# A change to a kernel

A Trainium2 kernel in raw Bass. Each change is traced through the code before it is run; then its result is given, and at the end why.

## The inputs

The reference program's inputs, by name, type and shape:

~~~text
x: float32 [8, 128, 256]
ctx_2048: float32 [8, 128, 256]
L0_attn_norm_w: float32 [256]
L0_attn_wq: float32 [2048, 256]
L0_attn_wk: float32 [2048, 256]
L0_attn_wv: float32 [2048, 256]
L0_attn_wo: float32 [256, 2048]
L0_attn_qA: float32 [16, 256]
L0_attn_qB: float32 [2048, 16]
L0_attn_kA: float32 [16, 256]
L0_attn_kB: float32 [2048, 16]
L0_attn_vA: float32 [16, 256]
L0_attn_vB: float32 [2048, 16]
L0_attn_oA: float32 [16, 2048]
L0_attn_oB: float32 [256, 16]
L0_xattn_time_decay: float32 [256]
L0_xattn_time_first: float32 [256]
L0_ffn_gate_cp: float32 [2033]
L0_ffn_up_cp: float32 [2033]
L0_ffn_down_cp: float32 [2033]
~~~

## The kernel

This version passes the check below. Parts that the changes do not touch are left out, as marked.

~~~python
from contextlib import ExitStack
import concourse.bass as bass
from concourse import mybir
F32 = mybir.dt.float32
F32R = mybir.dt.float32r
BF16 = mybir.dt.bfloat16
I32 = mybir.dt.int32
ALU = mybir.AluOpType
ACT = mybir.ActivationFunctionType
AX = mybir.AxisListType
P = 128
B, T, D = 8, 128, 256
H, DH = 16, 128
RANK = 16
WINDOW = 64
INTER = 1024
PAIRS = H // 2
GROUPS = 2
GB = B // GROUPS
GT = GB * T
DC = D // P
UNITS = PAIRS * GROUPS * 2
IB = INTER // P
CHUNK = 256
COLUMNS = D * INTER // P
RMS_EPS = 1e-6
LN_EPS = 1e-5
LORA_SCALE = 1.0 / RANK
NO_STATE = -1e38
FORGET = -2e38
MASKED = -3e38
RING = 4
BLK_Q0, BLK_K0, BLK_LV = 0, 1, 2
BLK_Q1, BLK_K1, BLK_V0 = 3, 4, 5
BLK_Q2, BLK_K2, BLK_LWO, BLK_GEN = 7, 8, 9, 10
BLK_LQK0, BLK_Q3, BLK_K3, BLK_V1, BLK_LQK1 = 13, 14, 15, 16, 18
PAIR_BLOCKS = 19
FIRST_BLOCKS = 6
BLK_Q = [BLK_Q0, BLK_Q1, BLK_Q2, BLK_Q3]
BLK_K = [BLK_K0, BLK_K1, BLK_K2, BLK_K3]
MID = {BLK_Q0: 0, BLK_K0: 1, BLK_Q1: 2, BLK_K1: 3, BLK_Q2: 4, BLK_K2: 5, BLK_GEN: 6, BLK_GEN + 1: 7,
       BLK_GEN + 2: 8, BLK_Q3: 9, BLK_K3: 10}
PAIR_MIDS = 11
CHUNKS = GROUPS * DC
FIRST_MIDS = 4
def block_at(p, k):
    if isinstance(p, int) and p == PAIRS - 1 and k > BLK_LQK0:
        k -= 1
    return FIRST_BLOCKS + PAIR_BLOCKS * p + k
def mid_at(p, k):
    return FIRST_MIDS + PAIR_MIDS * p + MID[k]
def bank_user_before(p, k):
    if k >= RING:
        return block_at(p, k - RING)
    if isinstance(p, int) and p == 0:
        return [0, 4, 5, 3][k]
    return block_at(p - 1, {0: BLK_V1, 1: BLK_V1 + 1, 2: BLK_LQK1, 3: BLK_K3}[k])
def wait_for(engine, sem, count):
    if isinstance(count, int) and count <= 0:
        return
    engine.wait_ge(sem, count)
def decoder_layer(nc, x, ctx_t, small, consts, lora_a, lora_b, w_qkv, w_o, knots, spline, piece, out):
    with ExitStack() as stack:
        def sb(name, shape, dt=F32):
            return stack.enter_context(nc.sbuf_tensor(name, shape, dt))
        def ps(name):
            return stack.enter_context(nc.psum_tensor(name, [P, 512], F32))
        def sem(name):
            return stack.enter_context(nc.semaphore(name))
# ... lines 70 to 87 left out
        w_sum = sb("w_sum", [P, 2, 512])
        wqk = [[sb(f"wqk{hh}_{part}", [P, 4, P], F32R) for part in ("hi", "lo")] for hh in range(2)]
        wv = [sb(f"wv_{part}", [P, DC, 2 * DH], F32R) for part in ("hi", "lo")]
        wo = [sb(f"wo_{part}", [P, 2, D], F32R) for part in ("hi", "lo")]
# ... lines 92 to 150 left out
        la_hi_ready, la_ready = sem("la_hi_ready"), sem("la_ready")
        blk_full, blk_mid, blk_free = sem("blk_full"), sem("blk_mid"), sem("blk_free")
        lb_hi_ready, lb_ready = sem("lb_hi_ready"), sem("lb_ready")
        w_hi_ready, w_ready = sem("w_hi_ready"), sem("w_ready")
        coef_made, coef_hi_ready, coef_ready = sem("coef_made"), sem("coef_hi_ready"), sem("coef_ready")
        piece_due = sem("piece_due")
        fw_hi_ready, fw_ready = sem("fw_hi_ready"), sem("fw_ready")
        turned_ready, q_ready, k_ready = sem("turned_ready"), sem("q_ready"), sem("k_ready")
        scores_ready, max_ready, exp_ready = sem("scores_ready"), sem("max_ready"), sem("exp_ready")
        inv_ready, prob_ready = sem("inv_ready"), sem("prob_ready")
# ... lines 161 to 182 left out
        def weight_views(w, p, part):
            if w < 2:
                dst = fw[w][part][:, bass.ds(CHUNK * p, CHUNK)].rearrange("p (h i) -> p h i", h=DC)
                return dst, made[:, w, :].rearrange("p (i h) -> p h i", h=DC)
            per = CHUNK // IB
            dst = fw[w][part][:, :].rearrange("p (i h) -> p i h", i=IB)[:, :, bass.ds(per * p, per)]
            return dst, made[:, w, :].rearrange("p (h i) -> p i h", i=IB)
        block = stack.enter_context(nc.Block())
        @block.sync
        def _(sp):
            def three_times(dst, src):
                for n in range(3):
                    ins = sp.dma_start(dst[32 * n:32 * n + 32], src)
                    yield ins
            def load_lora_b(e):
                for ins in three_times(lb_raw, lora_b[bass.ds(e, 1), :, :].rearrange("a r n -> (a r) n")):
                    ins.then_inc(got_lb, 16)
            def load_w(p):
                sp.dma_start(w_raw[:, :, :].rearrange("p k n -> p (k n)"),
                             w_qkv[bass.ds(p, 1), :, :].rearrange("a p n -> (a p) n")).then_inc(got_w, 16)
            def load_wo(p):
                sp.dma_start(wo_raw[:, :], w_o[bass.ds(p, 1), :, :].rearrange("a p n -> (a p) n")
                             ).then_inc(got_wo, 16)
            def load_spline(p):
                sp.dma_start(knot_rows[:, :], knots[bass.ds(p, 1), :, :].rearrange("a p n -> (a p) n")
                             ).then_inc(got_knots, 16)
                for n in range(3):
                    sp.dma_start(spline_tab[32 * n:32 * n + 32, :, :].rearrange("p k n -> p (k n)"),
                                 spline[bass.ds(p, 1), :, :].rearrange("a p n -> (a p) n")).then_inc(got_tab, 16)
            def load_piece(p):
                sp.dma_start(second[:, :], piece[bass.ds(p, 1), :, :].rearrange("a p n -> (a p) n")
                             ).then_inc(got_second, 16)
# ... lines 215 to 227 left out
            with sp.Fori(0, PAIRS - 1) as i:
                sp.wait_ge(blk_free, block_at(i, BLK_LV) + 1)
                load_w(i + 1)
                sp.wait_ge(coef_made, i + 1)
                load_spline(i + 1)
                sp.wait_ge(lb_ready, i + 2)
                load_lora_b(i + 2)
                sp.wait_ge(blk_free, block_at(i, BLK_LWO) + 1)
                load_wo(i + 1)
                sp.wait_ge(blk_free, block_at(i, BLK_GEN + 2) + 1)
                load_piece(i + 1)
            out_view = out.rearrange("b t d -> t b d")
# ... lines 240 to 244 left out
        def _(pe):
            def product(dst, lhs, rhs, first, last):
                (lh, ll), (rh, rl) = lhs, rhs
                pe.matmul(dst, lh, rh, start=first, stop=False, skip_group_check=True)
                pe.matmul(dst, lh, rl, start=False, stop=False, skip_group_check=True)
                return pe.matmul(dst, ll, rh, start=False, stop=last, skip_group_check=True)
            def bank_for(p, k):
                wait_for(pe, blk_free, bank_user_before(p, k) + 1)
                return ring[k % RING]
            def lora_qk(p, hh, k):
                bank = bank_for(p, k)
                for m in range(2):
                    for dc in range(DC):
                        n = 2 * m + dc
                        mm = pe.matmul(bank[:, P * n:P * n + P], la[:, m, P * dc:P * dc + P],
                                       lb[:, P * hh:P * hh + P], start=True, stop=True)
                mm.then_inc(blk_full, 1)
            def lora_v(p):
                bank = bank_for(p, BLK_LV)
                for dc in range(DC):
                    mm = pe.matmul(bank[:, 256 * dc:256 * dc + 256], la[:, 2, P * dc:P * dc + P],
                                   lb[:, 256:512], start=True, stop=True)
                mm.then_inc(blk_full, 1)
            def lora_o(p):
                wait_for(pe, lb_ready, p + 2)
                bank = bank_for(p, BLK_LWO)
                for hh in range(2):
                    mm = pe.matmul(bank[:, 256 * hh:256 * hh + 256], lb[:, 512 + P * hh:512 + P * hh + P],
                                   la[:, 3, :], start=True, stop=True)
                mm.then_inc(blk_full, 1)
            def project(p, c, m):
                g, hh = c // 2, c % 2
                wait_for(pe, w_ready, 4 * p + 1 + hh)
                bank = bank_for(p, (BLK_Q, BLK_K)[m][c])
                cols = slice(GT * g, GT * g + GT)
                for dc in range(DC):
                    w = [wqk[hh][part][:, 2 * m + dc, :] for part in range(2)]
                    mm = product(bank[:, :], w, (xt_hi[:, dc, cols], xt_lo[:, dc, cols]), dc == 0, dc == DC - 1)
                mm.then_inc(blk_full, 1)
            def values(p, g):
                wait_for(pe, w_ready, 4 * p + 3)
                for j in range(2):
                    bank = bank_for(p, (BLK_V0, BLK_V1)[g] + j)
                    for n in range(2):
                        b = GB * g + 2 * j + n
                        for dc in range(DC):
                            xs = [t[:, dc, T * b:T * b + T] for t in (xt_hi, xt_lo)]
                            mm = product(bank[:, 256 * n:256 * n + 256], xs, [wv[part][:, dc, :] for part in range(2)],
                                         dc == 0, dc == DC - 1)
                    mm.then_inc(blk_full, 1)
            def spline_weights(p, w):
                wait_for(pe, coef_ready, p + 1)
                bank = bank_for(p, BLK_GEN + w)
                pe.matmul(bank[:, :], phi[0:96, w, :], coef_hi[:, :, :].rearrange("p a n -> p (a n)"),
                          start=True, stop=False)
                pe.matmul(bank[:, :], phi[0:96, w, :], coef_lo[:, :, :].rearrange("p a n -> p (a n)"),
                          start=False, stop=True).then_inc(blk_full, 1)
            def scores(u, par):
                wait_for(pe, q_ready, u + 1)
                wait_for(pe, k_ready, u + 1)
                wait_for(pe, exp_ready, u)
                pe.matmul(s_bank[:, :], ident_b[:, :], mask_b[:, :].unsqueeze(1).to_broadcast([P, GB, T]),
                          start=True, stop=False)
                for b in range(GB):
                    mm = pe.matmul(s_bank[:, T * b:T * b + T], q_t[par][:, b, :], k_t[par][:, b, :],
                                   start=False, stop=b == GB - 1)
                mm.then_inc(scores_ready, 1)
            def turn_probs(u, par):
                wait_for(pe, prob_ready, u + 1)
                wait_for(pe, ot_ready, u)
                for b in range(GB):
                    mm = pe.transpose(to_bank[:, T * b:T * b + T], prob[par][:, b, :], ident)
                mm.then_inc(pt_full, 1)
            def probs_v(u, p, c):
                g, hh = c // 2, c % 2
                wait_for(pe, pt_ready, u + 1)
                wait_for(pe, blk_free, block_at(p, (BLK_V0, BLK_V1)[g] + 1) + 1)
                for b in range(GB):
                    mm = pe.matmul(to_bank[:, T * b:T * b + T], v_now[g][:, b, DH * hh:DH * hh + DH], pt[:, b, :],
                                   start=True, stop=True)
                mm.then_inc(ot_full, 1)
            def out_project(u, p, c):
                g, hh = c // 2, c % 2
                wait_for(pe, ot_ready, u + 1)
                if hh == 0:
                    wait_for(pe, w_ready, 4 * p + 4)
                    wait_for(pe, acc_added, 1 + 4 * p + 2 * g)
                for b in range(GB):
                    o = (ot_hi[:, b, :], ot_lo[:, b, :])
                    mm = product(wo_bank[b // 2][:, 256 * (b % 2):256 * (b % 2) + 256], o,
                                 [wo[part][:, hh, :] for part in range(2)], hh == 0 and b % 2 == 0, hh == 1)
                mm.then_inc(wo_full, 1)
            def slot(s, p, c):
                static = isinstance(s, int)
                active = not static or s < UNITS
                if c == 3 and (not static or p + 1 < PAIRS):
                    lora_qk(p, 0, BLK_LQK0)
                if active:
                    project(p, c, 0)
                if not static or 0 <= s - 1 < UNITS:
                    scores(s - 1, (c + 1) % 2)
                if active:
                    project(p, c, 1)
                if not static or 0 <= s - 2 < UNITS:
                    turn_probs(s - 2, c % 2)
                if not static or 0 <= s - 3 < UNITS:
                    out_project(s - 3, p - (c < 3), (c + 1) % 4)
                if active:
                    if c == 0:
                        lora_v(p)
                    if c == 1:
                        values(p, 0)
                    if c == 2:
                        lora_o(p)
                        spline_weights(p, 0)
                        spline_weights(p, 1)
                    if c == 3:
                        values(p, 1)
                        if not static or p + 1 < PAIRS:
                            lora_qk(p, 1, BLK_LQK1)
                if not static or 0 <= s - 2 < UNITS:
                    probs_v(s - 2, p - (c < 2), (c + 2) % 4)
                if active and c == 2:
                    spline_weights(p, 2)
            pe.wait_ge(got_cst, 16)
            for n in range(4):
                dc, g = n // 2, n % 2
                for j in range(GB):
                    b = GB * g + j
                    wait_for(pe, x_normed, b + 1)
                    mm = pe.transpose(ring[n][:, T * j:T * j + T], acc[:, b, P * dc:P * dc + P], ident)
                mm.then_inc(blk_full, 1)
            pe.wait_ge(la_ready, 1)
            pe.wait_ge(lb_ready, 1)
            for hh in range(2):
                pe.wait_ge(blk_free, 2 + hh)
                for m in range(2):
                    for dc in range(DC):
                        n = 2 * m + dc
                        mm = pe.matmul(ring[1 + hh][:, P * n:P * n + P], la[:, m, P * dc:P * dc + P],
                                       lb[:, P * hh:P * hh + P], start=True, stop=True)
                mm.then_inc(blk_full, 1)
            pe.wait_ge(blk_free, 4)
            pe.wait_ge(small_cast, 2)
            pe.wait_ge(phi_cast, 1)
            for s in range(4):
                slot(s, 0, s)
            with pe.Fori(1, PAIRS - 1) as pair:
                for c in range(4):
                    slot(4 * pair + c, pair, c)
            for s in range(UNITS - 4, UNITS + 2):
                slot(s, s // 4, s % 4)
            def x1_to_channels(g):
                wait_for(pe, ln_ready, GB * (g + 1))
                wait_for(pe, blk_free, block_at(PAIRS - 1, BLK_V1 + 1) + 1)
                for c in range(DC):
                    for j in range(GB):
                        mm = pe.transpose(x1_bank[g][c][:, T * j:T * j + T],
                                          x_raw[:, GB * g + j, P * c:P * c + P], ident)
                    mm.then_inc(x1t_full, 1)
            def y_to_tokens(g):
                wait_for(pe, y_ready, DC * (g + 1))
                if g == 0:
                    wait_for(pe, exp_ready, UNITS)
                    wait_for(pe, ot_ready, UNITS)
                for j, bank in enumerate((s_bank, to_bank)):
                    for n in range(2):
# ... lines 412 to 415 left out
            def x2_to_features(g):
                wait_for(pe, ln_ready, GB * (2 + g + 1))
                for c, bank in enumerate((s_bank, to_bank)):
                    for j in range(GB):
                        mm = pe.transpose(bank[:, T * j:T * j + T], x_raw[:, GB * g + j, P * c:P * c + P], ident)
                    mm.then_inc(x2t_full, 1)
            def down(g, ib):
# ... lines 423 to 426 left out
                for b in range(GB):
                    a = [part[:, b, :] for part in inner_parts[n % 2]]
                    mm = product(wo_bank[b // 2][:, 256 * (b % 2):256 * (b % 2) + 256], a,
                                 [fw[2][part][:, 256 * ib:256 * ib + 256] for part in range(2)],
                                 ib == 0 and b % 2 == 0, ib == IB - 1)
                mm.then_inc(down_full, 1)
            def ffn(g, after_up, after_down):
# ... lines 434 to 454 left out
            x1_to_channels(0)
            slot(UNITS + 2, PAIRS, 2)
            y_to_tokens(0)
            x1_to_channels(1)
            x2_to_features(0)
            wait_for(pe, fw_ready, 3 * PAIRS)
            ffn(0, {IB - 2: y_to_tokens}, {IB - 2: x2_to_features})
            ffn(1, {}, {})
        @block.scalar
        def _(act):
            copy = nc.scalar.activation
            def halves(p, c, m):
                k = (BLK_Q, BLK_K)[m][c]
                s = 4 * p + c
                wait_for(act, blk_full, block_at(p, k) + 1)
                wait_for(act, (q_ready, k_ready)[m], s)
                bank = ring[k % RING]
                flat = turned[m][:, :, :].rearrange("p b t -> p (b t)")
                copy(flat[0:64, :], bank[64:128, :], ACT.Copy)
                copy(flat[64:128, :], bank[0:64, :], ACT.Copy).then_inc(blk_mid, 1)
            def high_weights(n_parity, dst, free):
                wait_for(act, blk_free, free)
                copy(dst, w_sum[:, n_parity, :], ACT.Copy).then_inc(w_hi_ready, 1)
            def lora_high(e):
                wait_for(act, got_lb, 48 * (e + 1))
                copy(lb[:, :], lb_raw[:, :], ACT.Copy).then_inc(lb_hi_ready, 1)
            def flat3(t):
                return t.rearrange("p a b -> p (a b)")
            def exponentials(u, par):
                wait_for(act, max_ready, u + 1)
                wait_for(act, pt_full, u - 1)
                wait_for(act, inv_ready, u)
                for b in range(GB):
                    ins = copy(prob[par][:, b, :], s_bank[:, T * b:T * b + T], ACT.Exp,
                               bias=neg_max[:, b:b + 1], scale=1.0, accum_out=row_sum[:, b:b + 1])
                ins.then_inc(exp_ready, 1)
            def first_piece(p, w):
                k = BLK_GEN + w
                wait_for(act, blk_full, block_at(p, k) + 1)
                wait_for(act, fw_ready, 3 * p - 2 + w)
                copy(made[:, w, :], ring[k % RING][:, 0:CHUNK], ACT.Copy).then_inc(blk_mid, 1)
            def high_spline(p, w):
                wait_for(act, blk_free, block_at(p, BLK_GEN + w) + 1)
                dst, src = weight_views(w, p, 0)
                copy(dst, src, ACT.Copy).then_inc(fw_hi_ready, 1)
            def high_out(u):
                wait_for(act, ot_full, u + 1)
                wait_for(act, wo_full, u)
                copy(flat3(ot_hi[:, :, :]), to_bank[:, :], ACT.Copy).then_inc(ot_hi_ready, 1)
            def slot(s, p, c):
                static = isinstance(s, int)
                active = not static or s < UNITS
                if active:
                    halves(p, c, 0)
                if c == 3 and (not static or p + 1 < PAIRS):
                    wait_for(act, blk_full, block_at(p, BLK_LQK0) + 1)
                    high_weights(0, flat3(wqk[0][0][:, :, :]), block_at(p, BLK_LQK0) + 1)
                if not static or 0 <= s - 1 < UNITS:
                    exponentials(s - 1, (c + 1) % 2)
                if not static or 0 <= s - 2 < UNITS:
                    wait_for(act, pt_full, s - 1)
                    wait_for(act, ot_full, s - 2)
                    copy(flat3(pt[:, :, :]), to_bank[:, :], ACT.Copy).then_inc(pt_ready, 1)
                if active:
                    halves(p, c, 1)
                if active and c == 0:
                    wait_for(act, blk_full, block_at(p, BLK_LV) + 1)
                    high_weights(0, flat3(wv[0][:, :, :]), block_at(p, BLK_LV) + 1)
                if active and c == 1:
                    wait_for(act, blk_full, block_at(p, BLK_LV) + 1)
                    lora_high(p + 1)
                    wait_for(act, coef_made, p + 1)
                    if not static or p > 0:
                        wait_for(act, blk_full, block_at(p, BLK_GEN + 2) + 1 - PAIR_BLOCKS)
                    copy(flat3(coef_hi[:, :, :]), flat3(coef[:, :, :]), ACT.Copy).then_inc(coef_hi_ready, 1)
                if active and c == 2:
                    wait_for(act, blk_full, block_at(p, BLK_LWO) + 1)
                    wait_for(act, wo_full, 4 * p)
                    high_weights(1, flat3(wo[0][:, :, :]), block_at(p, BLK_LWO) + 1)
                    for w in range(3):
                        first_piece(p, w)
                if not static or 0 <= s - 2 < UNITS:
                    high_out(s - 2)
                if c == 3 and (not static or p + 1 < PAIRS):
                    wait_for(act, blk_full, block_at(p, BLK_LQK1) + 1)
                    high_weights(1, flat3(wqk[1][0][:, :, :]), block_at(p, BLK_LQK1) + 1)
                if active and c == 2:
                    for w in range(3):
                        high_spline(p, w)
            act.dma_start(sm[:, :, :], small).then_inc(got_small, 16)
            act.dma_start(cst[:, :, :], consts).then_inc(got_cst, 16)
            for b in range(B):
                wait_for(act, got_x, 32)
                if b:
                    act.wait_ge(squared, b)
                copy(squares[:, :], x_raw[:, b, :], ACT.Square, accum_out=sum_sq[:, b:b + 1]).then_inc(squared, 1)
            act.wait_ge(got_cst, 16)
            copy(phi[:, :, :], cst[:, 6:9, :], ACT.Copy).then_inc(phi_cast, 1)
            act.wait_ge(got_la, 48)
            copy(la[:, :, :], la_raw[:, :, :], ACT.Copy, scale=LORA_SCALE).then_inc(la_hi_ready, 1)
            lora_high(0)
            act.wait_ge(got_small, 16)
            for n in range(4):
                dc, g = n // 2, n % 2
                act.wait_ge(blk_full, n + 1)
                copy(xt_hi[:, dc, GT * g:GT * g + GT], ring[n][:, :], ACT.Copy, scale=sm[:, 0, dc:dc + 1]
                     ).then_inc(blk_mid, 1)
            copy(decay[:, :], sm[:, 1, :], ACT.Exp).then_inc(decay_exp, 1)
            for hh in range(2):
                act.wait_ge(blk_full, 5 + hh)
                high_weights(hh, flat3(wqk[hh][0][:, :, :]), 5 + hh)
            for s in range(4):
                slot(s, 0, s)
            with act.Fori(1, PAIRS - 1) as pair:
                for c in range(4):
                    slot(4 * pair + c, pair, c)
            for s in range(UNITS - 4, UNITS + 2):
                slot(s, s // 4, s % 4)
            def copy_k(n):
                g, c = n // DC, n % DC
                wait_for(act, x1t_full, n + 1)
                wait_for(act, exts_set, 5)
                wait_for(act, e_new_arg, n - 1)
                wait_for(act, add_k_arg, n - 1)
                copy(k_ext[n % 2][:, :, 1:], x1_bank[g][c][:, :].rearrange("p (b t) -> p b t", b=GB), ACT.Copy
                     ).then_inc(k_copied, 1)
            def exponential(n, buf, argument, ready):
                wait_for(act, argument, n + 1)
                copy(buf, buf, ACT.Exp).then_inc(ready, 1)
            def exp_keep(n):
                exponential(n, keep[:, :, 1:], keep_arg, keep_ready)
            def exp_add_k(n):
                exponential(n, add_k[:, :, 1:], add_k_arg, add_k_ready)
            def exp_old(n):
                exponential(n, e_old[n % 2][:, :, :], e_old_arg, e_old_ready)
            def exp_new(n):
                exponential(n, e_new[n % 2][:, :, :], e_new_arg, e_new_ready)
            def x2_high(g):
                for c, bank in enumerate((s_bank, to_bank)):
                    wait_for(act, x2t_full, DC * g + c + 1)
                    copy(xt_hi[:, c, GT * g:GT * g + GT], bank[:, :], ACT.Copy).then_inc(x2t_hi, 1)
            def ffn(g, between):
                def high(n):
                    wait_for(act, up_used, n + 1)
                    wait_for(act, down_full, n - 1)
                    copy(flat3(inner_parts[n % 2][0][:, :, :]), flat3(gated[n % 2][:, :, :]), ACT.Copy
                         ).then_inc(inner_hi_ready, 1)
                for ib in range(IB):
                    n = IB * g + ib
                    wait_for(act, gate_full, n + 1)
                    wait_for(act, gate_used, n - 1)
                    copy(flat3(th[n % 2]), ring[2 * (n % 2)][:, :], ACT.Tanh, scale=0.5).then_inc(tanh_ready, 1)
                    if ib:
                        high(n - 1)
# ... lines 609 to 629 left out
        def _(dve):
            v = nc.vector
            def flat3(t):
                return t.rearrange("p a b -> p (a b)")
            def flat(t):
                return flat3(t[:, :, :])
            def low(dst, src, high):
                return v.tensor_tensor(dst, src, high.bitcast(F32), ALU.subtract)
            def cosine(p, c, m):
                k = (BLK_Q, BLK_K)[m][c]
                wait_for(dve, blk_mid, mid_at(p, k) + 1)
                wait_for(dve, (q_ready, k_ready)[m], 4 * p + c)
                v.tensor_tensor(straight[m][:, :, :], ring[k % RING][:, :].rearrange("p (b t) -> p b t", b=GB),
                                rope_cos[m].unsqueeze(1).to_broadcast([P, GB, T]), ALU.mult).then_inc(blk_free, 1)
            def sum_weights(n, parity, k, blk, raw, got, count):
                wait_for(dve, blk_full, blk + 1)
                wait_for(dve, got, count)
                wait_for(dve, w_ready, n - 1)
                v.tensor_tensor(w_sum[:, parity, :], ring[k % RING][:, :], raw, ALU.add).then_inc(blk_free, 1)
            def lora_low(e):
                wait_for(dve, lb_hi_ready, e + 1)
                low(lb[32:64, :], lb_raw[32:64, :], lb[32:64, :]).then_inc(lb_ready, 1)
            def add_rotated(u, p, c, m, ready):
                dst = (q_t, k_t)[m][c % 2]
                wait_for(dve, turned_ready, 2 * u + m + 1)
                wait_for(dve, blk_free, block_at(p, (BLK_Q, BLK_K)[m][c]) + 1)
                wait_for(dve, scores_ready, u - 1)
                v.tensor_tensor(dst[:, :, :], straight[m][:, :, :], turned[m][:, :, :], ALU.add).then_inc(ready, 1)
            def add_to_acc(u, p, g):
                wait_for(dve, wo_full, u + 1)
                wait_for(dve, acc_added, 1 + 4 * p)
                for j in range(2):
                    part = acc[:, GB * g + 2 * j:GB * g + 2 * j + 2, :]
                    v.tensor_tensor(flat3(part), wo_bank[j][:, :], flat3(part), ALU.add).then_inc(acc_added, 1)
            def new_values(p, g, j):
                k = (BLK_V0, BLK_V1)[g] + j
                wait_for(dve, blk_full, block_at(p, k) + 1)
                v.tensor_copy(flat3(v_now[g][:, 2 * j:2 * j + 2, :]), ring[k % RING][:, :]).then_inc(blk_free, 1)
            def second_piece(p, w):
                k = BLK_GEN + w
                wait_for(dve, blk_mid, mid_at(p, k) + 1)
                wait_for(dve, got_second, 16 * (p + 1))
                dve.sem_inc(piece_due, 1)
                v.copy_predicated(made[:, w, :], second[:, :], ring[k % RING][:, CHUNK:2 * CHUNK]
                                  ).then_inc(blk_free, 1)
            def low_spline(p, w):
                wait_for(dve, fw_hi_ready, 3 * p + w + 1)
                dst, src = weight_views(w, p, 1)
                low(dst, src, weight_views(w, p, 0)[0]).then_inc(fw_ready, 1)
            def slot(s, p, c):
                static = isinstance(s, int)
                active = not static or s < UNITS
                if c == 3 and (not static or p + 1 < PAIRS):
                    sum_weights(4 * p + 4, 0, BLK_LQK0, block_at(p, BLK_LQK0), w_raw[:, 0, :], got_w, 16 * (p + 2))
                if active and c % 2 == 1 and (not static or s >= 4):
                    add_to_acc(s - 4, p - 1, c // 2)
                if not static or 0 <= s - 1 < UNITS:
                    wait_for(dve, scores_ready, s)
                    wait_for(dve, exp_ready, s - 1)
                    v.tensor_reduce(neg_max[:, :], s_bank[:, :].rearrange("p (b t) -> p b t", b=GB), AX.X, ALU.max,
                                    negate=True).then_inc(max_ready, 1)
                if active:
                    cosine(p, c, 0)
                if not static or 0 <= s - 1 < UNITS:
                    wait_for(dve, exp_ready, s)
                    wait_for(dve, prob_ready, s - 1)
                    v.reciprocal(row_inv[:, :], row_sum[:, :]).then_inc(inv_ready, 1)
                if active:
                    cosine(p, c, 1)
                if static and s >= UNITS and c % 2 == 0:
                    add_to_acc(s - 3, p - 1, (c + 1) % 4 // 2)
                if active:
                    if c in (1, 3):
                        new_values(p, c // 2, 0)
                    add_rotated(s, p, c, 0, q_ready)
                    if c == 0:
                        sum_weights(4 * p + 2, 0, BLK_LV, block_at(p, BLK_LV), w_raw[:, 2, :], got_w, 16 * (p + 1))
                    if c in (1, 3):
                        new_values(p, c // 2, 1)
                    if c == 2:
                        sum_weights(4 * p + 3, 1, BLK_LWO, block_at(p, BLK_LWO), wo_raw[:, :], got_wo, 16 * (p + 1))
                    add_rotated(s, p, c, 1, k_ready)
                    if c == 1:
                        lora_low(p + 1)
                    if c == 2:
                        for w in range(3):
                            second_piece(p, w)
                    if c == 3 and (not static or p + 1 < PAIRS):
                        sum_weights(4 * p + 5, 1, BLK_LQK1, block_at(p, BLK_LQK1), w_raw[:, 1, :], got_w, 16 * (p + 2))
                if static and s == UNITS:
                    dve.wait_ge(acc_added, 1 + 4 * (PAIRS - 1) + 2)
                    norm_stats(0, 0, acc)
                if not static or 0 <= s - 2 < UNITS:
                    wait_for(dve, ot_hi_ready, s - 1)
                    low(flat(ot_lo), to_bank[:, :], flat(ot_hi)).then_inc(ot_ready, 1)
                if active and c == 2:
                    for w in range(3):
                        low_spline(p, w)
            def norm_stats(n, g, src):
                half_at = n % 2
                wait_for(dve, ln_ready, GB * (n - 1))
                for j in range(GB):
                    v.bn_stats(stats[:, half_at, j, :], src[:, GB * g + j, :]).then_inc(stats_step, 1)
                for j in range(GB):
                    wait_for(dve, stats_step, GB * n + j + 1)
                    v.bn_aggr(mean_var[:, half_at, j, :], stats[:, half_at, j, :]).then_inc(stats_ready, 1)
            def norm_apply(n, g, src):
                half_at = n % 2
                wait_for(dve, ln_inv_ready, n + 1)
                wait_for(dve, stats_ready, GB * n + GB)
                for j in range(GB):
                    b = GB * g + j
                    v.tensor_scalar(x_raw[:, b, :], src[:, b, :], mean_var[:, half_at, j, 0:1],
                                    ln_inv[:, half_at, j:j + 1], ALU.subtract, ALU.mult).then_inc(ln_ready, 1)
            dve.wait_ge(la_hi_ready, 1)
            v.scalar_tensor_tensor(la[64:96, :, :], la_raw[64:96, :, :], LORA_SCALE, la[64:96, :, :].bitcast(F32),
                                   ALU.mult, ALU.subtract).then_inc(la_ready, 1)
            lora_low(0)
            for b in range(B):
                wait_for(dve, rms_ready, 1)
                v.tensor_scalar(acc[:, b, :], x_raw[:, b, :], rms_inv[:, b:b + 1], None, ALU.mult).then_inc(x_normed, 1)
            dve.wait_ge(got_cst, 16)
            v.tensor_copy(ident_b[:, :], ident).then_inc(small_cast, 1)
            v.tensor_copy(mask_b[:, :], cst[:, 5, :]).then_inc(small_cast, 1)
            for n in range(4):
                dc, g = n // 2, n % 2
                cols = slice(GT * g, GT * g + GT)
                dve.wait_ge(blk_mid, n + 1)
                v.scalar_tensor_tensor(xt_lo[:, dc, cols], ring[n][:, :], sm[:, 0, dc:dc + 1],
                                       xt_hi[:, dc, cols].bitcast(F32), ALU.mult, ALU.subtract).then_inc(blk_free, 1)
            sum_weights(0, 0, 1, 4, w_raw[:, 0, :], got_w, 16)
            sum_weights(1, 1, 2, 5, w_raw[:, 1, :], got_w, 16)
            dve.wait_ge(blk_full, 4)
            v.tensor_scalar(acc[:, :, :], x_raw[:, :, :], 2.0, None, ALU.mult).then_inc(acc_added, 1)
            for s in range(4):
# ... lines 765 to 780 left out
            for t in (keep, add_k, add_v):
                v.memset(t[:, :, 0:1], 0.0).then_inc(exts_set, 1)
            for s in range(UNITS - 4, UNITS + 1):
                slot(s, s // 4, s % 4)
            def scan_top(n):
                wait_for(dve, k_copied, n + 1)
                wait_for(dve, keep_arg, n)
                wait_for(dve, e_old_arg, n)
                wait_for(dve, add_k_arg, n)
                v.tensor_tensor_scan(flat(top), flat(decay_tab[n % DC]), flat(k_ext[n % 2]), NO_STATE, ALU.add, ALU.max
                                     ).then_inc(top_ready, 1)
            def make_peak(n):
                c = n % DC
                wait_for(dve, top_ready, n + 1)
                wait_for(dve, e_old_arg, n - 1)
                wait_for(dve, e_new_arg, n - 1)
                v.scalar_tensor_tensor(peak[n % 2][:, :, :], k_ext[n % 2][:, :, 1:], sm[:, 2, c:c + 1], top[:, :, 0:T],
                                       ALU.add, ALU.max).then_inc(peak_ready, 1)
            def arg_new(n):
                c = n % DC
                wait_for(dve, peak_ready, n + 1)
                wait_for(dve, new_v_ready, n - 1)
                wait_for(dve, den_ready, n - 1)
                v.scalar_tensor_tensor(e_new[n % 2][:, :, :], k_ext[n % 2][:, :, 1:], sm[:, 2, c:c + 1],
                                       peak[n % 2][:, :, :], ALU.add, ALU.subtract).then_inc(e_new_arg, 1)
            def arg_keep(n):
                c = n % DC
                wait_for(dve, top_ready, n + 1)
                wait_for(dve, aa_ready, n)
                wait_for(dve, bb_ready, n)
                v.scalar_tensor_tensor(keep[:, :, 1:], top[:, :, 0:T], decay[:, c:c + 1], top[:, :, 1:],
                                       ALU.add, ALU.subtract).then_inc(keep_arg, 1)
            def scan_bb(n):
                wait_for(dve, keep_ready, n + 1)
                wait_for(dve, add_k_ready, n + 1)
                wait_for(dve, den_old_ready, n)
                v.tensor_tensor_scan(flat(bb), flat(keep), flat(add_k), 0.0, ALU.mult, ALU.add).then_inc(bb_ready, 1)
            def scan_aa(n):
                wait_for(dve, keep_ready, n + 1)
                wait_for(dve, add_v_ready, n + 1)
                wait_for(dve, num_old_ready, n)
                v.tensor_tensor_scan(flat(aa), flat(keep), flat(add_v), 0.0, ALU.mult, ALU.add).then_inc(aa_ready, 1)
            def add_den(n):
                wait_for(dve, den_old_ready, n + 1)
                wait_for(dve, e_new_ready, n + 1)
                v.tensor_tensor(den[:, :, :], den[:, :, :], e_new[n % 2][:, :, :], ALU.add).then_inc(den_ready, 1)
            def invert_den(n):
                wait_for(dve, den_ready, n + 1)
                wait_for(dve, y_ready, n)
                v.reciprocal(den_inv[:, :, :], den[:, :, :]).then_inc(den_inv_ready, 1)
            def make_y(n):
                g, c = n // DC, n % DC
                wait_for(dve, num_ready, n + 1)
                wait_for(dve, den_inv_ready, n + 1)
                wait_for(dve, y_full, 2 * g)
                v.tensor_tensor(y_t[c][:, :, :], num[:, :, :], den_inv[:, :, :], ALU.mult).then_inc(y_ready, 1)
            def add_y(g):
                for j, bank in enumerate((s_bank, to_bank)):
                    part = flat3(x_raw[:, GB * g + 2 * j:GB * g + 2 * j + 2, :])
                    wait_for(dve, y_full, 2 * g + j + 1)
                    v.tensor_tensor(part, bank[:, :], part, ALU.add).then_inc(y_added, 1)
                dve.wait_ge(y_added, 2 * g + 2)
            def x2_low(g):
                for c, bank in enumerate((s_bank, to_bank)):
                    cols = slice(GT * g, GT * g + GT)
                    wait_for(dve, x2t_hi, DC * g + c + 1)
                    low(xt_lo[:, c, cols], bank[:, :], xt_hi[:, c, cols]).then_inc(x2t_ready, 1)
            def ffn(g, between):
                for ib in range(IB):
                    n = IB * g + ib
                    wait_for(dve, tanh_ready, n + 1)
                    wait_for(dve, inner_ready, n - 1)
                    v.scalar_tensor_tensor(flat(gated[n % 2]), flat3(th[n % 2]), 1.0, ring[2 * (n % 2)][:, :],
                                           ALU.add, ALU.mult).then_inc(gate_used, 1)
                    wait_for(dve, gate_used, n + 1)
# ... lines 856 to 860 left out
            def second_stats(g):
                norm_stats(2 + g, g, x_raw)
            def second_apply(g):
                norm_apply(2 + g, g, x_raw)
            def add_down(g):
                wait_for(dve, down_full, IB * (g + 1))
                for j in range(2):
                    part = flat3(x_raw[:, GB * g + 2 * j:GB * g + 2 * j + 2, :])
                    v.scalar_tensor_tensor(part, wo_bank[j][:, :], 0.5, part, ALU.mult, ALU.add
                                           ).then_inc(down_added, 1)
                dve.wait_ge(down_added, 2 * g + 2)
            norm_apply(0, 0, acc)
            dve.wait_ge(w_ready, 4 * PAIRS)
            v.memset(k_second[:, :, 0:1], NO_STATE).then_inc(exts_set, 1)
            slot(UNITS + 1, PAIRS, 1)
            dve.wait_ge(tables_step, 1 + 3 * DC)
            dve.wait_ge(exts_set, 5)
# ... lines 878 to 881 left out
            arg_keep(0)
            slot(UNITS + 2, PAIRS, 2)
            scan_bb(0)
            scan_top(1)
            scan_aa(0)
            make_peak(1)
            arg_new(1)
            arg_keep(1)
            add_den(0)
            invert_den(0)
            scan_bb(1)
            scan_aa(1)
            add_den(1)
            make_y(0)
            invert_den(1)
            make_y(1)
            dve.wait_ge(acc_added, 1 + 4 * PAIRS)
            norm_stats(1, 1, acc)
            add_y(0)
            second_stats(0)
            norm_apply(1, 1, acc)
            second_apply(0)
            x2_low(0)
            scan_top(2)
            make_peak(2)
            arg_new(2)
            arg_keep(2)
            ffn(0, [[(scan_bb, 2), (scan_top, 3)], [(scan_aa, 2), (make_peak, 3), (arg_new, 3), (arg_keep, 3)],
                    [(add_den, 2), (invert_den, 2)], [(make_y, 2), (scan_bb, 3), (scan_aa, 3)],
                    [(add_den, 3), (invert_den, 3)], [(make_y, 3)], [(add_y, 1), (second_stats, 1)],
                    [(second_apply, 1)]])
            x2_low(1)
            add_down(0)
            norm_stats(4, 0, x_raw)
            norm_apply(4, 0, x_raw)
            ffn(1, [[]] * IB)
            add_down(1)
            norm_stats(5, 1, x_raw)
            norm_apply(5, 1, x_raw)
        @block.gpsimd
        def _(pool):
            gp = nc.gpsimd
            def flat3(t):
                return t.rearrange("p a b -> p (a b)")
            def sine(p, c, m):
                s = 4 * p + c
                wait_for(pool, blk_mid, mid_at(p, (BLK_Q, BLK_K)[m][c]) + 1)
                gp.tensor_tensor(turned[m][:, :, :], turned[m][:, :, :],
                                 rope_sin[m].unsqueeze(1).to_broadcast([P, GB, T]), ALU.mult).then_inc(turned_ready, 1)
            def low_weights(n, parity, dst, high):
                wait_for(pool, w_hi_ready, n + 1)
                gp.tensor_tensor(dst, w_sum[:, parity, :], high.bitcast(F32), ALU.subtract).then_inc(w_ready, 1)
            def slot(s, p, c):
                static = isinstance(s, int)
                active = not static or s < UNITS
                if active and c == 1:
                    wait_for(pool, got_knots, 16 * (p + 1))
                    wait_for(pool, got_tab, 48 * (p + 1))
                    wait_for(pool, coef_ready, p)
                    gp.tensor_tensor(coef[:, :, :], spline_tab[:, :, :],
                                     knot_rows[:, :].unsqueeze(1).to_broadcast([96, 2, CHUNK]), ALU.mult
                                     ).then_inc(coef_made, 1)
                if active and c == 0 and (not static or p > 0):
                    low_weights(4 * p + 1, 1, flat3(wqk[1][1][:, :, :]), flat3(wqk[1][0][:, :, :]))
                if active:
                    sine(p, c, 0)
                if c == 3 and (not static or p + 1 < PAIRS):
                    low_weights(4 * p + 4, 0, flat3(wqk[0][1][:, :, :]), flat3(wqk[0][0][:, :, :]))
                if not static or 0 <= s - 1 < UNITS:
                    par = (c + 1) % 2
                    wait_for(pool, inv_ready, s)
                    gp.tensor_tensor(prob[par][:, :, :], prob[par][:, :, :],
                                     row_inv[:, :].unsqueeze(2).to_broadcast([P, GB, T]), ALU.mult
                                     ).then_inc(prob_ready, 1)
                if active:
                    sine(p, c, 1)
                if active and c == 0:
                    low_weights(4 * p + 2, 0, flat3(wv[1][:, :, :]), flat3(wv[0][:, :, :]))
                if active and c == 1:
                    wait_for(pool, coef_hi_ready, p + 1)
                    gp.tensor_tensor(flat3(coef_lo[:, :, :]), flat3(coef[:, :, :]),
                                     flat3(coef_hi[:, :, :]).bitcast(F32), ALU.subtract).then_inc(coef_ready, 1)
                if active and c == 2:
                    low_weights(4 * p + 3, 1, flat3(wo[1][:, :, :]), flat3(wo[0][:, :, :]))
            gp.memset(half[:, :], -0.5).then_inc(half_set, 1)
            pool.wait_ge(squared, B)
            gp.tensor_scalar(mean_sq[:, :], sum_sq[:, :], 1.0 / D, RMS_EPS, ALU.mult, ALU.add).then_inc(rms_step, 1)
            pool.wait_ge(rms_step, 1)
            pool.wait_ge(half_set, 1)
            gp.tensor_tensor(rms_inv[:, :], mean_sq[:, :], half[:, :], ALU.pow).then_inc(rms_ready, 1)
            for hh in range(2):
                low_weights(hh, hh, flat3(wqk[hh][1][:, :, :]), flat3(wqk[hh][0][:, :, :]))
            pool.wait_ge(got_cst, 16)
            for s in range(4):
                slot(s, 0, s)
            with pool.Fori(1, PAIRS - 1) as pair:
                for c in range(4):
                    slot(4 * pair + c, pair, c)
            for s in range(UNITS - 4, UNITS + 3):
                slot(s, s // 4, s % 4)
            def norm_inverse(n):
                half_at = n % 2
                wait_for(pool, stats_ready, GB * (n + 1))
                wait_for(pool, ln_ready, GB * (n - 1))
                gp.tensor_scalar(var_eps[:, half_at, :], mean_var[:, half_at, :, 1], LN_EPS, None, ALU.add
                                 ).then_inc(ln_step, 1)
                wait_for(pool, ln_step, n + 1)
                gp.tensor_tensor(ln_inv[:, half_at, :], var_eps[:, half_at, :], half[:, 0:GB], ALU.pow
                                 ).then_inc(ln_inv_ready, 1)
            def v_part(n):
                g, c = n // DC, n % DC
                return v_t[:, c, GT * g:GT * g + GT].rearrange("p (b t) -> p b t", b=GB)
            def arg_old(n):
                wait_for(pool, peak_ready, n + 1)
                wait_for(pool, den_old_ready, n - 1)
                wait_for(pool, num_old_ready, n - 1)
                gp.tensor_tensor(e_old[n % 2][:, :, :], top[:, :, 0:T], peak[n % 2][:, :, :], ALU.subtract
                                 ).then_inc(e_old_arg, 1)
            def arg_add_k(n):
                wait_for(pool, top_ready, n + 1)
                wait_for(pool, add_v_ready, n)
                wait_for(pool, bb_ready, n)
                gp.tensor_tensor(add_k[:, :, 1:], k_ext[n % 2][:, :, 1:], top[:, :, 1:], ALU.subtract).then_inc(add_k_arg, 1)
            def make_add_v(n):
                wait_for(pool, add_k_ready, n + 1)
                wait_for(pool, aa_ready, n)
                gp.tensor_tensor(add_v[:, :, 1:], add_k[:, :, 1:], v_part(n), ALU.mult).then_inc(add_v_ready, 1)
            def old_den(n):
                wait_for(pool, bb_ready, n + 1)
                wait_for(pool, e_old_ready, n + 1)
                wait_for(pool, den_inv_ready, n)
                gp.tensor_tensor(den[:, :, :], e_old[n % 2][:, :, :], bb[:, :, 0:T], ALU.mult
                                 ).then_inc(den_old_ready, 1)
            def old_num(n):
                wait_for(pool, aa_ready, n + 1)
                wait_for(pool, e_old_ready, n + 1)
                wait_for(pool, y_ready, n)
                gp.tensor_tensor(num[:, :, :], e_old[n % 2][:, :, :], aa[:, :, 0:T], ALU.mult
                                 ).then_inc(num_old_ready, 1)
            def make_new_v(n):
                wait_for(pool, e_new_ready, n + 1)
                wait_for(pool, num_ready, n)
                gp.tensor_tensor(new_v[:, :, :], e_new[n % 2][:, :, :], v_part(n), ALU.mult).then_inc(new_v_ready, 1)
            def add_num(n):
                wait_for(pool, num_old_ready, n + 1)
                wait_for(pool, new_v_ready, n + 1)
                gp.tensor_tensor(num[:, :, :], num[:, :, :], new_v[:, :, :], ALU.add).then_inc(num_ready, 1)
            def ffn(g, between):
                for ib in range(IB):
                    n = IB * g + ib
                    for step, chunk in between[ib]:
                        step(chunk)
                    wait_for(pool, inner_hi_ready, n + 1)
                    hi, lo = inner_parts[n % 2]
                    gp.tensor_tensor(lo[:, :, :], gated[n % 2][:, :, :], hi[:, :, :].bitcast(F32), ALU.subtract
                                     ).then_inc(inner_ready, 1)
# ... lines 1038 to 1152 left out
def kernel(**inputs):
# ... lines 1154 to 1159 left out
    for name, a in lay_out(inputs).items():
        a = _np.ascontiguousarray(a)
        arrays[f"in_{name}_dram"] = a
        args.append(nc.dram_tensor(f"in_{name}_dram", a.shape, _mybir.dt.from_np(a.dtype), kind="ExternalInput").ap())
    args.append(nc.dram_tensor("out_0_dram", (B, T, D), F32, kind="ExternalOutput").ap())
# ... lines 1165 to 1168 left out
~~~

## The check

Each version is built for the chip and then run in the instruction-level simulator with its race detector on. The run must end, and the outputs must be finite and agree with the reference within bounds. A version can fail by a data race, a semaphore race, a deadlock, NaN or inf, wrong values, a read of memory that it has not written, or a refusal by the build. The simulator fills memory that was never written with NaN and refuses most reads of bytes that still belong to an earlier tile.

## Change 1, to the kernel above

~~~diff
--- before.py
+++ after.py
@@ -341,10 +341,9 @@
                     lora_qk(p, 0, BLK_LQK0)
                 if active:
                     project(p, c, 0)
+                    project(p, c, 1)
                 if not static or 0 <= s - 1 < UNITS:
                     scores(s - 1, (c + 1) % 2)
-                if active:
-                    project(p, c, 1)
                 if not static or 0 <= s - 2 < UNITS:
                     turn_probs(s - 2, c % 2)
                 if not static or 0 <= s - 3 < UNITS:
@@ -506,17 +505,16 @@
                 active = not static or s < UNITS
                 if active:
                     halves(p, c, 0)
-                if c == 3 and (not static or p + 1 < PAIRS):
-                    wait_for(act, blk_full, block_at(p, BLK_LQK0) + 1)
-                    high_weights(0, flat3(wqk[0][0][:, :, :]), block_at(p, BLK_LQK0) + 1)
-                if not static or 0 <= s - 1 < UNITS:
-                    exponentials(s - 1, (c + 1) % 2)
+                    halves(p, c, 1)
                 if not static or 0 <= s - 2 < UNITS:
                     wait_for(act, pt_full, s - 1)
                     wait_for(act, ot_full, s - 2)
                     copy(flat3(pt[:, :, :]), to_bank[:, :], ACT.Copy).then_inc(pt_ready, 1)
-                if active:
-                    halves(p, c, 1)
+                if not static or 0 <= s - 1 < UNITS:
+                    exponentials(s - 1, (c + 1) % 2)
+                if c == 3 and (not static or p + 1 < PAIRS):
+                    wait_for(act, blk_full, block_at(p, BLK_LQK0) + 1)
+                    high_weights(0, flat3(wqk[0][0][:, :, :]), block_at(p, BLK_LQK0) + 1)
                 if active and c == 0:
                     wait_for(act, blk_full, block_at(p, BLK_LV) + 1)
                     high_weights(0, flat3(wv[0][:, :, :]), block_at(p, BLK_LV) + 1)
@@ -683,32 +681,31 @@
                     sum_weights(4 * p + 4, 0, BLK_LQK0, block_at(p, BLK_LQK0), w_raw[:, 0, :], got_w, 16 * (p + 2))
                 if active and c % 2 == 1 and (not static or s >= 4):
                     add_to_acc(s - 4, p - 1, c // 2)
+                if active:
+                    cosine(p, c, 0)
                 if not static or 0 <= s - 1 < UNITS:
                     wait_for(dve, scores_ready, s)
                     wait_for(dve, exp_ready, s - 1)
                     v.tensor_reduce(neg_max[:, :], s_bank[:, :].rearrange("p (b t) -> p b t", b=GB), AX.X, ALU.max,
                                     negate=True).then_inc(max_ready, 1)
                 if active:
-                    cosine(p, c, 0)
+                    cosine(p, c, 1)
+                    add_rotated(s, p, c, 0, q_ready)
+                    add_rotated(s, p, c, 1, k_ready)
+                if static and s >= UNITS and c % 2 == 0:
+                    add_to_acc(s - 3, p - 1, (c + 1) % 4 // 2)
                 if not static or 0 <= s - 1 < UNITS:
                     wait_for(dve, exp_ready, s)
                     wait_for(dve, prob_ready, s - 1)
                     v.reciprocal(row_inv[:, :], row_sum[:, :]).then_inc(inv_ready, 1)
                 if active:
-                    cosine(p, c, 1)
-                if static and s >= UNITS and c % 2 == 0:
-                    add_to_acc(s - 3, p - 1, (c + 1) % 4 // 2)
-                if active:
-                    if c in (1, 3):
-                        new_values(p, c // 2, 0)
-                    add_rotated(s, p, c, 0, q_ready)
                     if c == 0:
                         sum_weights(4 * p + 2, 0, BLK_LV, block_at(p, BLK_LV), w_raw[:, 2, :], got_w, 16 * (p + 1))
                     if c in (1, 3):
+                        new_values(p, c // 2, 0)
                         new_values(p, c // 2, 1)
                     if c == 2:
                         sum_weights(4 * p + 3, 1, BLK_LWO, block_at(p, BLK_LWO), wo_raw[:, :], got_wo, 16 * (p + 1))
-                    add_rotated(s, p, c, 1, k_ready)
                     if c == 1:
                         lora_low(p + 1)
                     if c == 2:
@@ -934,6 +931,11 @@
             def slot(s, p, c):
                 static = isinstance(s, int)
                 active = not static or s < UNITS
+                if active and c == 0 and (not static or p > 0):
+                    low_weights(4 * p + 1, 1, flat3(wqk[1][1][:, :, :]), flat3(wqk[1][0][:, :, :]))
+                if active:
+                    sine(p, c, 0)
+                    sine(p, c, 1)
                 if active and c == 1:
                     wait_for(pool, got_knots, 16 * (p + 1))
                     wait_for(pool, got_tab, 48 * (p + 1))
@@ -941,20 +943,14 @@
                     gp.tensor_tensor(coef[:, :, :], spline_tab[:, :, :],
                                      knot_rows[:, :].unsqueeze(1).to_broadcast([96, 2, CHUNK]), ALU.mult
                                      ).then_inc(coef_made, 1)
-                if active and c == 0 and (not static or p > 0):
-                    low_weights(4 * p + 1, 1, flat3(wqk[1][1][:, :, :]), flat3(wqk[1][0][:, :, :]))
-                if active:
-                    sine(p, c, 0)
-                if c == 3 and (not static or p + 1 < PAIRS):
-                    low_weights(4 * p + 4, 0, flat3(wqk[0][1][:, :, :]), flat3(wqk[0][0][:, :, :]))
                 if not static or 0 <= s - 1 < UNITS:
                     par = (c + 1) % 2
                     wait_for(pool, inv_ready, s)
                     gp.tensor_tensor(prob[par][:, :, :], prob[par][:, :, :],
                                      row_inv[:, :].unsqueeze(2).to_broadcast([P, GB, T]), ALU.mult
                                      ).then_inc(prob_ready, 1)
-                if active:
-                    sine(p, c, 1)
+                if c == 3 and (not static or p + 1 < PAIRS):
+                    low_weights(4 * p + 4, 0, flat3(wqk[0][1][:, :, :]), flat3(wqk[0][0][:, :, :]))
                 if active and c == 0:
                     low_weights(4 * p + 2, 0, flat3(wv[1][:, :, :]), flat3(wv[0][:, :, :]))
                 if active and c == 1:
~~~

### Trace

1. The diff, in order.
 - PE `slot`: `project(p, c, 1)` moves ahead of `scores(s - 1)`; ring banks, `blk_full`.
 - ACT `slot`: both `halves` first, then the `pt` copy, then `exponentials`, then the LQK0 `high_weights`; `turned`, `blk_mid`, `pt`, `prob`, `w_hi_ready`.
 - DVE `slot`: `cosine` 0 before the reduce, both `add_rotated` before the reciprocal, the tail `add_to_acc` before it, `new_values` 0 after it; `blk_free`, `q_ready`, `k_ready`, `inv_ready`, `acc_added`.
 - Pool `slot`: `low_weights(4 * p + 1)` and both `sine` first, then `coef`, probabilities, `low_weights(4 * p + 4)`; `turned_ready`, `w_ready`.

 No operand or shape changes.

2. Do the counted semaphores still name the right block? PE for pair p issues 0,1,2 | 3,4,5,6 | 7,8,9,10,11,12 | 13,14,15,16,17,18, as before, since `scores` uses no ring bank. DVE frees Q0,K0,LV | Q1,K1,V0,6 | Q2,K2,LWO,GEN.. | LQK0,Q3,K3,16,17,LQK1: the same sequence. ACT raises `blk_mid` as Q,K per slot with the GEN pieces in c=2, matching `MID`. `w_hi_ready` and `w_ready` keep 4p+1, 4p+2, 4p+3, 4p+4. The counts agree.

3. Can the earlier K projection block PE? K0 (bank 1) needs block 17 of the previous pair; K1=4 needs Q0; K2=8 needs K1; K3=15 needs GEN+1=11. All are freed in an earlier DVE slot. For p=0, K0 waits `blk_free` 5, met by the prologue `sum_weights`. The weights for c=1 need `w_ready` 4p+2, raised by Pool in slot c=0. Nothing in slot s's attention work feeds these waits.

4. Does ACT's new order form a cycle, the `pt` copy now before `exponentials`? At s=10 the copy waits `pt_full` 9 and `ot_full` 8. `turn_probs(8)` follows `scores(9)`, which needs `q_ready`, `k_ready` 10 and `exp_ready` 9, all from slot 9. The turn needs `prob_ready` 9 and `ot_ready` 8, also slot 9. So the copy does not need `exp(9)`; that one needs `max_ready` 10, from the reduce behind `cosine` 0, whose `blk_mid` ACT has already issued. No cycle.

5. Can DVE stall in `add_rotated` before the reciprocal? It waits `turned_ready` 2s+1 and 2s+2. Pool gives both right after the possible `low_weights(4 * p + 1)`, which needs `w_hi_ready` 4p+2 from the previous c=3 slot. `coef` now stands behind the sines and waits only on DMA and its own `coef_ready`. `scores_ready` s-1 comes from slot s-1. The reciprocal then needs `exp_ready` s, independent of DVE work behind it.

6. Buffers in `turned` and `straight`: `halves` waits `q_ready`/`k_ready` s, so unit s-1 has been added. The sine waits `blk_mid`, and each add waits its `blk_free` and `turned_ready`. Same-engine visibility is therefore semaphored, which the Trainium skill's VectorE page asks for. `q_t`/`k_t` of the same parity are guarded by `scores_ready` s-1.

7. Attention buffers. `prob[par]`: `exponentials(u)` waits `pt_full` u-1, so unit u-2 is transposed. `row_sum` is held by `inv_ready` u, `neg_max` by `exp_ready`, `row_inv` by `prob_ready`. `pt` is held by `ot_full` s-2. `to_bank` alternates by `pt_ready`, `ot_full`, `ot_hi_ready`, `ot_ready`. In `s_bank` ACT reads only after `max_ready`, so no two engines meet in a bank, the collision the skill's PSUM page warns about.

8. `new_values` has no explicit wait for old `probs_v` readers. `values(p, 0)` in slot 4p+1 follows unit 4p-3's `probs_v` in slot 4p-1; `values(p, 1)` in 4p+3 follows unit 4p-1's in 4p+1. The skill's TensorE page states matmuls complete in program order, so `blk_full` covers it.

9. Slot c=3, delayed LQK0: ACT's write to `wqk[0]` waits `blk_full` of LQK0, issued after the last `project(p, 2, 1)`. Pool's low half comes after the probabilities and before the next c=0 projection needs it. DVE's LQK1 sum waits `w_ready` 4p+4, met by c=2's low half, not by the delayed one. Closed.

10. Slot c=2: `first_piece(2)` waits PE's `spline_weights(2)`, after `probs_v`, whose `pt_ready` now comes earlier. Bank 0 needs K2, freed before DVE reaches the GEN pieces.

11. Tail, s=32: DVE reduces unit 31, then `add_to_acc(29, 7, 0)` waits `wo_full` 30. PE's `out_project(29)` needs `ot_ready` 30 (slot 31) and follows `turn_probs(30)`, which needs `prob_ready` 31 (slot 31). None needs the reciprocal of unit 31 or what follows. At s=34 only `add_to_acc(31, 7, 1)` and `out_project(31)` remain. First trips s=0, 1 have non-positive waits skipped.

12. No fault was met. The riskiest new order is the tail `add_to_acc` ahead of the reciprocal, closed by `wait_for(dve, wo_full, u + 1)` being met from slots already finished. A pass is forecast.

Verdict before the run: it passes the check (chance of passing: 92 in 100).

### Result

The version passed the check.

## Why change 1 passed

A near version failed with a data race:

~~~text
PsumBankConflict: PSUM bank conflict (core 0): PE WRITE(ring1) and the earlier DVE READ(ring1) both use PSUM bank 1, partitions 0-31, and nothing orders them: the earlier instruction is DVE instruction #49 and engine PE is only synchronized with DVE instructions through #48.
Prior Instruction I-2329 : DVE TensorTensor wait:S[w_ready]>=3 out=[dt.float32@w_sum_set:[[1024, 128], [1, 512]]] in=[dt.float32@ring1_set:[[512, 128], [1, 512]], dt.float32@w_raw_set:[[1536, 128], [1, 512]]] op=AluOpType.add  update:S[blk_free]++1
[cut]
~~~

From that version to this one:

~~~diff
--- before.py
+++ after.py
@@ -678,10 +678,10 @@
                 static = isinstance(s, int)
                 active = not static or s < UNITS
+                if c == 3 and (not static or p + 1 < PAIRS):
+                    sum_weights(4 * p + 4, 0, BLK_LQK0, block_at(p, BLK_LQK0), w_raw[:, 0, :], got_w, 16 * (p + 2))
                 if active and c % 2 == 1 and (not static or s >= 4):
                     add_to_acc(s - 4, p - 1, c // 2)
                 if active:
                     cosine(p, c, 0)
-                if c == 3 and (not static or p + 1 < PAIRS):
-                    sum_weights(4 * p + 4, 0, BLK_LQK0, block_at(p, BLK_LQK0), w_raw[:, 0, :], got_w, 16 * (p + 2))
                 if not static or 0 <= s - 1 < UNITS:
                     wait_for(dve, scores_ready, s)
~~~

`blk_free` is one counter. PE's wait `blk_free, bank_user_before(p, k) + 1` protects a bank only if DVE frees blocks in the order in which PE numbers them. That is a rule of the code.

The easiest place to break it is DVE's slot c=3. The change moves `cosine(p, c, 0)` ahead of the reduce, close to `sum_weights(4 * p + 4, 0, BLK_LQK0, ...)`. LQK0 is block 13 and Q3 is 14, so the sum must stay first. It does: it stands before `add_to_acc` and the cosine, and the frees run 13, 14, 15, 16, 17, 18.

The near version put the cosine first. Q3's increment then brought the count to LQK0's value while the sum still had ring1 to read. `wait:S[w_ready]>=3` in the message fits n = 4, the LQK0 sum at p = 0. DVE #49 is that read, and PE was synchronized only through #48, likely the cosine. The PE write is likely block 17 (`BLK_V1 + 1`), also in bank 1, whose wait is for LQK0. The message reports the bank conflict with nothing ordering the two.

ACT's `high_weights` also waits for `block_at(p, BLK_LQK0) + 1`, but it stands behind `exponentials`, whose `max_ready` comes from the reduce, behind the sum in both versions.

On a chip. No chip run of this version is shown, and a pass in the simulator leaves that open.

The trace in hindsight. The forecast was right. Step 2 decided it: it lists DVE's frees as "LQK0,Q3,K3,16,17,LQK1" and matches them with PE's numbering, the order the near version broke. Step 3 is false for the first pair: "The weights for c=1 need `w_ready` 4p+2, raised by Pool in slot c=0"; at p = 0 that low half comes from the prologue loop `for hh in range(2)`, because the slot's call requires p > 0. Its conclusion stands. Step 12 put the greatest risk in the tail `add_to_acc`; the near run shows a break in the DVE order at c=3. Its reason, "being met from slots already finished", is not exact: `wo_full` 30 comes from `out_project(29)` in PE's own slot 32, and only what that waits for comes from slot 31, as step 11 has it. The pass settles in the simulator the deadlock doubts of steps 4, 5 and 11. DVE's loop over the pairs and the declarations of the PSUM banks are in left-out lines; steps 2 and 7 take them as given.

To carry over. When consumers of a ring that share one counting semaphore are reordered on their engine, check that their increments still come in the producer's block order, slot by slot, including blocks used only in some slots such as LQK0 at c=3.
